# A change to a kernel

A Trainium2 kernel in Tile for eight cores. Each change is traced through the code before it is run; then its result is given, and at the end why.

## The inputs

From the reference program:

~~~python
kernel_name = 'mk_adaln_d1_jaxref_r2_8eb56f'
_drawn_inputs = setup_float32
def setup_float32(seed: int=0):
    np.random.seed(seed)
    _w = jnp.asarray
    def _L0_attn_setup():
        import jax, jax.numpy as jnp
        import numpy as np
        DIM = 512
        EPS = 1e-12
        def _rmsnorm(x, gamma):
            norm = jnp.sqrt(jnp.sum(x * x, axis=-1, keepdims=True))
            scale = jnp.asarray(np.sqrt(x.shape[-1]), x.dtype)
            return x / jnp.maximum(norm, EPS) * scale * gamma
        key = jax.random.key(0)
        k1, k2, k3 = jax.random.split(key, 3)
        b, n, d = (2, 2048, DIM)
        x = jax.random.normal(k1, (b, n, d), dtype=jnp.float32)
        w_qkva = jax.random.normal(k2, (3 * d, d), dtype=jnp.float32) * (1.0 / np.sqrt(d))
        gamma = jnp.ones((d,), dtype=jnp.float32)
        return {'x': x, 'gamma': gamma, 'w_qkva': w_qkva}
    _L0_attn_in = _L0_attn_setup()
    def _L0_ffn_setup():
        import jax, jax.numpy as jnp
        import numpy as np
        K = 2
        CAP_FACTOR = 1.25
        key = jax.random.key(0)
        ks = jax.random.split(key, 6)
        B, T, C, H, E = (8, 1024, 512, 2048, 8)
        return {'x': jax.random.normal(ks[0], (B, T, C), dtype=jnp.float32), 'Wr': jax.random.normal(ks[1], (C, E), dtype=jnp.float32) * 0.02, 'W1': jax.random.normal(ks[2], (E, C, H), dtype=jnp.float32) * 0.02, 'b1': jax.random.normal(ks[3], (E, H), dtype=jnp.float32) * 0.02, 'W2': jax.random.normal(ks[4], (E, H, C), dtype=jnp.float32) * 0.02, 'b2': jax.random.normal(ks[5], (E, C), dtype=jnp.float32) * 0.02}
    _L0_ffn_in = _L0_ffn_setup()
    _L0_c = _w((lambda *s: np.random.randn(*s).astype(np.float32) * 0.05)(4, 512))
    _L0_wmod = _w((lambda *s: np.random.randn(*s).astype(np.float32) * 0.05)(512, 6 * 512) * 512 ** (-0.5))
    _d = {'L0_attn_x': _L0_attn_in['x'], 'L0_attn_gamma': _L0_attn_in['gamma'], 'L0_attn_w_qkva': _L0_attn_in['w_qkva'], 'L0_ffn_Wr': _L0_ffn_in['Wr'], 'L0_ffn_W1': _L0_ffn_in['W1'], 'L0_ffn_b1': _L0_ffn_in['b1'], 'L0_ffn_W2': _L0_ffn_in['W2'], 'L0_ffn_b2': _L0_ffn_in['b2'], 'L0_c': _L0_c, 'L0_wmod': _L0_wmod}
    _x0 = _d['L0_attn_x']
    _d['L0_attn_x'] = jax.random.normal(jax.random.fold_in(jax.random.key(0), 1), (4, 2048, 512), dtype=_x0.dtype)
    del _x0
    return _d
def setup_float32(seed=0):
    import zlib
    import numpy as np
    out = dict(_drawn_inputs(seed))
    spreads = {'L0_attn_gamma': (1.0, 0.2)}
    factors = {'L0_ffn_Wr': 4.154,
     'L0_ffn_W1': 4.39,
     'L0_ffn_b1': 8.0,
     'L0_ffn_W2': 3.63,
     'L0_ffn_b2': 26.619}
    for name, (base, spread) in spreads.items():
        noise = np.random.default_rng([zlib.crc32(name.encode()), seed]).standard_normal(out[name].shape)
        drawn = base * np.exp(spread * noise) if base else spread * noise
        out[name] = jnp.asarray(drawn.astype(out[name].dtype))
    for name, factor in factors.items():
        out[name] = (out[name] * factor).astype(out[name].dtype)
    return out
def setup_inputs():
    return {k: jnp.asarray(v).astype(jnp.bfloat16) for k, v in setup_float32(0).items()}
~~~

## The kernel

This version passes the check below.

~~~python
import numpy as np
import concourse.bass as bass
from concourse import mybir
from concourse.libnrt import PhysicalAddress, logical_to_physical_core_id
from concourse.replica_groups import get_dma_mask_from_physical
F32 = mybir.dt.float32
F16 = mybir.dt.float16
BF16 = mybir.dt.bfloat16
I32 = mybir.dt.int32
ACT = mybir.ActivationFunctionType
ALU = mybir.AluOpType
AX = mybir.AxisListType
NB, T, D, E, H, CAP = 4, 2048, 512, 8, 2048, 320
NC = 8
TL = T // NC
SP = 107
NS = 3 * SP
ALL = ("core_a", "core_b", "hbm")
def input_shard_spec():
    return {
        "L0_attn_x": (None, ALL, None),
        "L0_ffn_W1": (ALL, None, None),
        "L0_ffn_b1": (ALL, None),
        "L0_ffn_W2": (ALL, None, None),
        "L0_ffn_b2": (ALL, None),
    }
def _tables():
    p = np.arange(128)
    t = np.arange(TL)
    f16, f32 = np.float16, np.float32
    r = np.arange(8)
    h128 = np.zeros((128, 128 + 2 * TL), f16)
    h128[:, 0:128] = np.eye(128)
    for j in range(2):
        h128[:, 128 + j * TL : 128 + (j + 1) * TL] = 2 * p[:, None] + j <= t[None, :]
    f128 = np.zeros((128, 128 + 8 + 8 + 3), f32)
    f128[:, 0:128] = np.eye(128)
    f128[:, 128:136] = r * NS - 1.0
    f128[:, 136:144] = -1e-6 * r
    f128[:SP, 144:147] = 3 * np.arange(SP)[:, None] + np.arange(3)[None, :]
    f8 = np.broadcast_to((3 * np.arange(SP)[None, :] + np.arange(3)[:, None]).reshape(1, NS), (8, NS)).astype(f32).copy()
    h8 = np.zeros((8, 17), f16)
    h8[:, 0:8] = r[:, None] < r[None, :]
    h8[:, 8:16] = r[:, None] <= r[None, :]
    h8[:, 16] = 256.0 * r
    core = np.zeros((8, 128, 104), f32)
    for c in range(8):
        m = np.zeros((8, 8), f32)
        m[:, 0:4] = ((r > 0) & (r < c))[:, None]
        m[:, 4:8] = (r < c)[:, None]
        n = np.zeros((4, 8), f32)
        n[:] = (r > 0) & (r >= c)
        core[c, :, 0:64] = m.reshape(64)
        core[c, :, 64:96] = n.reshape(32)
        core[c, :, 96:104] = r < c
    return dict(h128=h128, f128=f128, f8=f8, h8=h8, core=core)
def kernel(tc, ins, outs):
    nc = tc.nc
    V, S, G, PE = nc.vector, nc.scalar, nc.gpsimd, nc.tensor
    out = outs[0]
    x_in, gamma, wqkva = ins["L0_attn_x"], ins["L0_attn_gamma"], ins["L0_attn_w_qkva"]
    wr_in, w1_in, b1_in = ins["L0_ffn_Wr"], ins["L0_ffn_W1"], ins["L0_ffn_b1"]
    w2_in, b2_in, c_in, wmod_in = ins["L0_ffn_W2"], ins["L0_ffn_b2"], ins["L0_c"], ins["L0_wmod"]
    tb = {k: nc.inline_tensor(v, name="tbl_" + k) for k, v in _tables().items()}
    Xd = [nc.dram_tensor(f"xd{b}", [8, 128, 1024], F16) for b in range(NB)]
    Yd = [nc.dram_tensor(f"yd{b}", [8, SP, 3 * D], BF16) for b in range(NB)]
    with (
        tc.sbuf_pool(name="const", bufs=1) as K,
        tc.sbuf_pool(name="work", bufs=2) as W,
        tc.psum_pool(name="psum", bufs=2) as P,
    ):
        ev = [K.tile([64, 128], F32, name=f"ev{b}") for b in range(NB)]
        incs = [K.tile([8, TL], F16, name=f"inc{b}") for b in range(NB)]
        tots = [K.tile([8, 8], F32, name=f"tots{b}") for b in range(NB)]
        Ob = [K.tile([128, 7, 1024], BF16, name=f"Ob{i}") for i in range(2)]
        shared = [z[:] for z in ev + incs + tots + Ob] + [z[:] for z in Xd + Yd]
        pid = nc.sync.partition_id()
        xt = [K.tile([128, 2, D], BF16, name=f"x{b}") for b in range(NB)]
        def load(name, shape, dt, src, **kw):
            t_ = K.tile(shape, dt, name=name, **kw)
            nc.sync.dma_start(out=t_[:], in_=src)
            return t_
        def loadx(b):
            nc.sync.dma_start(out=xt[b][:], in_=x_in[b].rearrange("(p j) d -> p j d", j=2))
        wraw = K.tile([128, 12, D], BF16, name="wraw", tag="w2")
        wqv = wqkva.rearrange("(m p) d -> p m d", p=128)
        def loadw(g):
            nc.sync.dma_start(out=wraw[:, 4 * g : 4 * g + 4, :], in_=wqv[:, 4 * g : 4 * g + 4, :])
        crow = load("crow", [4, D], BF16, c_in[:, :])
        id16t = load("id16", [128, 128], F16, tb["h128"][:, 0:128])
        wmv = wmod_in.rearrange("(k p) n -> p k n", p=128)
        wma = K.tile([128, 4, 1024], BF16, name="wma", tag="h1")
        nc.sync.dma_start(out=wma[:], in_=wmv[:, :, 0:1024])
        loadx(0)
        loadw(2)
        gT0 = load("gT0", [128, 4], BF16, gamma.rearrange("(k p) -> p k", p=128))
        loadw(1)
        loadw(0)
        loadx(1)
        f128 = load("f128", [128, 147], F32, tb["f128"][:, :])
        wmb = K.tile([128, 4, 2048], BF16, name="wmb", tag="w1")
        nc.sync.dma_start(out=wmb[:], in_=wmv[:, :, 1024:3072])
        wr0 = load("wr0", [128, 4, 8], BF16, wr_in.rearrange("(k p) e -> p k e", p=128))
        coret = K.tile([128, 104], F32, name="coret")
        nc.sync.dma_start(out=coret[:], in_=tb["core"][bass.ds(pid, 1), :, :].rearrange("o p f -> (o p) f"))
        loadx(2)
        Ut = load("U", [128, 2 * TL], F16, tb["h128"][:, 128:])
        f8 = load("f8", [8, NS], F32, tb["f8"][:, :])
        h8 = load("h8", [8, 17], F16, tb["h8"][:, :])
        b1T0 = load("b1T0", [128, 16], BF16, b1_in[0].rearrange("(k p) -> p k", p=128))
        b2T0 = load("b2T0", [128, 4], BF16, b2_in[0].rearrange("(k p) -> p k", p=128))
        loadx(3)
        id16, U = id16t[:], Ut[:].rearrange("p (j t) -> p j t", j=2)
        ident, rowadd, tie, slotv = f128[:, 0:128], f128[:, 128:136], f128[:, 136:144], f128[0:SP, 144:147]
        cM = coret[:, 0:64].rearrange("p (r i) -> p r i", r=8)
        cN = coret[:, 64:96].rearrange("p (i r) -> p i r", i=4)
        cB = coret[:, 96:104]
        ones32 = K.tile([128, 128], F32, name="ones32")
        zeros = K.tile([128, TL], F32, name="zeros")
        mhalf = K.tile([128, 2], F32, name="mhalf")
        idb = K.tile([128, 128], BF16, name="idb")
        gT = K.tile([128, 4], F32, name="gT")
        G.memset(mhalf[:], -0.5)
        G.memset(ones32[:], 1.0)
        G.memset(zeros[:], 0.0)
        dz = K.tile([128, 512], BF16, name="dz", tag="dz")
        V.memset(dz[:], 0.0)
        scT = K.tile([128, 4, 4], F16, name="scT")
        scB = K.tile([128, 4, 4, 128], F16, name="scB")
        modT = K.tile([128, 24, 4], F32, name="modT")
        Abc = K.tile([128, NB, D], F16, name="Abc", tag="Abc")
        Sbc = K.tile([128, NB, D], F16, name="Sbc", tag="Sbc")
        wT = K.tile([128, 4, 3 * D], F16, name="wT")
        gaT = K.tile([128, 4, 4], F32, name="gaT")
        gbT = K.tile([128, 4, 4], F32, name="gbT")
        gbb = K.tile([128, 4, 4], F32, name="gbb")
        A2s = K.tile([128, 4, 4], F32, name="A2s")
        b1T = K.tile([128, 16], F32, name="b1T")
        b2T = K.tile([128, 4], F32, name="b2T")
        wrf = K.tile([128, 4, NB, 8], F32, name="wrf")
        wx = K.tile([128, 4, NB, 2, 8], F16, name="wx")
        wg = K.tile([128, 4, NB, 2, 8], F16, name="wg")
        wsum = K.tile([128, NB, 8], F32, name="wsum")
        cst = K.tile([128, NB, 8], F32, name="cst")
        x1 = [K.tile([128, 2, D], F16, name=f"x1_{b}") for b in range(NB)]
        st = [dict() for _ in range(NB)]
        def warm(n):
            pz = P.tile([128, 512], F32, name="pz", tag="mm", bufs=4)
            for _ in range(n):
                PE.matmul(pz[:], dz[:, 0:128], dz[:], start=True, stop=True)
        def silu_c():
            sig = K.tile([4, D], F32, name="sigc")
            S.activation(sig[:], crow[:], ACT.Sigmoid)
            V.tensor_copy(idb[:], id16)
            sc = K.tile([4, D], F16, name="sc")
            V.tensor_tensor(sc[:], crow[:], sig[:], ALU.mult)
            pt = P.tile([128, 4, 4], F16, name="tpc", tag="sm")
            for k in range(4):
                PE.transpose(pt[:, k, :], sc[:, k * 128 : (k + 1) * 128], id16[0:4, 0:4])
            V.tensor_copy(scT[:], pt[:])
            V.tensor_copy(scB[:], scT[:].unsqueeze(3).to_broadcast([128, 4, 4, 128]))
            V.tensor_copy(gT[:], gT0[:])
        def modbc(b):
            for n in range(2):
                pm = P.tile([128, D], F32, name="pmb", tag="mm", bufs=4)
                for k in range(4):
                    PE.matmul(pm[:], scB[:, k, b, :], wma[:, k, n * D : (n + 1) * D], start=k == 0, stop=k == 3)
                if n == 0:
                    S.copy(Sbc[:, b, :], pm[:])
                else:
                    S.activation(Abc[:, b, :], pm[:], ACT.Identity, bias=ones32[:, 0:1])
        def w_transposes(g):
            for h in range(2):
                pw = P.tile([128, 2, 4, 128], BF16, name="pw", tag="tp")
                for i in range(2):
                    k = 2 * h + i
                    for m in range(4):
                        PE.transpose(pw[:, i, m, :], wraw[:, 4 * g + m, k * 128 : (k + 1) * 128], idb[:])
                for i in range(2):
                    k = 2 * h + i
                    dst, src = wT[:, k, g * D : (g + 1) * D], pw[:, i].rearrange("p m c -> p (m c)")
                    if i or g == 0:
                        S.activation(dst, src, ACT.Copy, scale=gT[:, k : k + 1])
                    else:
                        V.tensor_scalar(dst, src, gT[:, k : k + 1], None, ALU.mult)
        def mod2():
            pm = P.tile([128, 16, 4], F32, name="pm", tag="sm")
            for m in range(16):
                for k in range(4):
                    PE.matmul(pm[:, m, :], wmb[:, k, m * 128 : (m + 1) * 128], scT[:, k, :], start=k == 0, stop=k == 3)
            S.copy(modT[:, 8:24, :], pm[:])
            yield
            sgn = W.tile([128, 4, 4], F32, name="sgn")
            V.tensor_scalar(sgn[:], modT[:, 8:12, :], 0.0, 2.0, ALU.is_ge, ALU.mult)
            mag = W.tile([128, 4, 4], F32, name="mag")
            V.scalar_tensor_tensor(mag[:], modT[:, 8:12, :], -1.0, modT[:, 8:12, :], ALU.mult, ALU.max)
            V.tensor_scalar(mag[:], mag[:], 0.25, None, ALU.max)
            V.scalar_tensor_tensor(gaT[:], sgn[:], -1.0, mag[:], ALU.add, ALU.mult)
            V.tensor_scalar(A2s[:], modT[:, 16:20, :], 1.0, None, ALU.add)
            bc = [128, 4, NB, 8]
            wrb = wr0[:].unsqueeze(2).to_broadcast(bc)
            V.tensor_tensor(wrf[:], wrb, A2s[:].unsqueeze(3).to_broadcast(bc), ALU.mult)
            V.tensor_copy(wx[:, :, :, 0, :], wrf[:])
            V.tensor_tensor(wx[:, :, :, 1, :], wrf[:], wx[:, :, :, 0, :], ALU.subtract)
            wgf = K.tile(bc, F32, name="wgf")
            V.tensor_tensor(wgf[:], wrf[:], gaT[:].unsqueeze(3).to_broadcast(bc), ALU.mult)
            V.tensor_copy(wg[:, :, :, 0, :], wgf[:])
            V.tensor_tensor(wg[:, :, :, 1, :], wgf[:], wg[:, :, :, 0, :], ALU.subtract)
            wsb = K.tile(bc, F32, name="wsb")
            G.tensor_tensor(wsb[:], wrb, modT[:, 12:16, :].unsqueeze(3).to_broadcast(bc), ALU.mult)
            sgb = W.tile([128, 4, 4], F32, name="sgb")
            G.tensor_scalar(sgb[:], modT[:, 20:24, :], 0.0, 2.0, ALU.is_ge, ALU.mult)
            G.tensor_scalar(sgb[:], sgb[:], -1.0, None, ALU.add)
            mgb = W.tile([128, 4, 4], F32, name="mgb")
            G.tensor_tensor(mgb[:], sgb[:], modT[:, 20:24, :], ALU.mult)
            G.tensor_scalar(mgb[:], mgb[:], 0.25, None, ALU.max)
            G.tensor_tensor(gbT[:], sgb[:], mgb[:], ALU.mult)
            G.tensor_copy(b1T[:], b1T0[:])
            G.tensor_copy(b2T[:], b2T0[:])
            G.tensor_tensor(gbb[:], gbT[:], b2T[:].unsqueeze(2).to_broadcast([128, 4, 4]), ALU.mult)
            yield
            pc = P.tile([128, 2, NB, 8], F32, name="pc", tag="sm")
            for n, src in enumerate((wrf, wsb)):
                for k in range(4):
                    PE.matmul(pc[:, n], ones32[:], src[:, k], start=k == 0, stop=k == 3)
            S.copy(wsum[:], pc[:, 0])
            V.tensor_tensor(cst[:], pc[:, 1], tie.unsqueeze(1).to_broadcast([128, NB, 8]), ALU.add)
        def s1(b):
            src = xt[b]
            bs = W.tile([128, 2, 6], F32, name="bs")
            mv = W.tile([128, 2, 2], F32, name="mv")
            for j in range(2):
                V.bn_stats(bs[:, j, :], src[:, j, :])
            for j in range(2):
                V.bn_aggr(mv[:, j, :], bs[:, j, :])
            ve = W.tile([128, 2], F32, name="ve")
            V.tensor_scalar(ve[:], mv[:, :, 1], 1e-5, None, ALU.add)
            rs = W.tile([128, 2], F32, name="rs")
            G.tensor_tensor(rs[:], ve[:], mhalf[:], ALU.pow)
            yield
            nm = W.tile([128, 2], F32, name="nm")
            V.scalar_tensor_tensor(nm[:], mv[:, :, 0], -1.0, rs[:], ALU.mult, ALU.mult)
            h = W.tile([128, 2, D], F16, name="h")
            for j in range(2):
                V.tensor_scalar(h[:, j, :], src[:, j, :], rs[:, j : j + 1], nm[:, j : j + 1], ALU.mult, ALU.add)
            sq = W.tile([128, D], BF16, name="sq", bufs=1)
            n2 = W.tile([128, 2], F32, name="n2")
            for j in range(2):
                V.tensor_tensor(h[:, j, :], h[:, j, :], Abc[:, b, :], ALU.mult)
                V.tensor_tensor(h[:, j, :], h[:, j, :], Sbc[:, b, :], ALU.add)
                S.activation(sq[:], h[:, j, :], ACT.Square, accum_out=n2[:, j : j + 1])
            yield
            nx = W.tile([128, 2], F32, name="nx")
            V.tensor_scalar(nx[:], n2[:], 1e-24, None, ALU.max)
            rn = W.tile([128, 2], F32, name="rn")
            G.tensor_tensor(rn[:], nx[:], mhalf[:], ALU.pow)
            yield
            tp = P.tile([128, 4, 2, 128], F16, name="tp1", tag="tp")
            for j in range(2):
                V.tensor_scalar(h[:, j, :], h[:, j, :], rn[:, j : j + 1], float(np.sqrt(512.0)), ALU.mult, ALU.mult)
                for k in range(4):
                    PE.transpose(tp[:, k, j, :], h[:, j, k * 128 : (k + 1) * 128], id16)
            hn = W.tile([128, 4, TL], F16, name="hn")
            S.copy(hn[:].rearrange("q k (p j) -> q k j p", j=2), tp[:])
            st[b]["hn"] = hn
            yield
        def s1x(b):
            tp = P.tile([128, 4, 2, 128], BF16, name="tpx", tag="tp")
            for j in range(2):
                for k in range(4):
                    PE.transpose(tp[:, k, j, :], xt[b][:, j, k * 128 : (k + 1) * 128], idb[:])
            xT = W.tile([128, 4, 2, 128], BF16, name="xT")
            S.copy(xT[:], tp[:])
            st[b]["xT"] = xT
        def s2(b):
            hn = st[b]["hn"]
            a = W.tile([128, 4, TL], F32, name="a", bufs=1)
            loc = W.tile([128, 4, TL], F16, name="loc")
            pr = W.tile([128, 4, TL], F16, name="pr")
            q = W.tile([128, 4, TL], F16, name="q")
            def mm(dst, m):
                for k in range(4):
                    PE.matmul(dst, wT[:, k, m * 128 : (m + 1) * 128], hn[:, k, :], start=k == 0, stop=k == 3)
            for k in range(4):
                pm = P.tile([128, 2, TL], F32, name="pak", tag="mm", bufs=4)
                mm(pm[:, 0, :], 8 + k)
                mm(pm[:, 1, :], 4 + k)
                S.activation(a[:, k, :], pm[:, 0, :], ACT.Sigmoid)
                V.tensor_tensor_scan(loc[:, k, :], a[:, k, :], pm[:, 1, :], 0.0, ALU.mult, ALU.add)
                V.tensor_tensor_scan(pr[:, k, :], a[:, k, :], zeros[:], 1.0, ALU.mult, ALU.add)
                yield
            mk = W.tile([128, 8], F32, name="mk")
            V.tensor_copy(mk[:, 0:4], pr[:, :, TL - 1])
            V.tensor_copy(mk[:, 4:8], loc[:, :, TL - 1])
            pk = P.tile([8, 128], F32, name="pk", tag="sm")
            PE.transpose(pk[:], mk[:], ident)
            msg = W.tile([8, 128], F32, name="msg")
            V.tensor_copy(msg[:], pk[:])
            send(b, 0, ev[b][:], msg[:], repeat="R i c -> S (R i) c")
            yield
            for h in range(2):
                pm = P.tile([128, 2, TL], F32, name="pq", tag="mm", bufs=4)
                mm(pm[:, 0, :], 2 * h)
                mm(pm[:, 1, :], 2 * h + 1)
                S.copy(q[:, 2 * h : 2 * h + 2, :], pm[:])
            yield
            ql = W.tile([128, 4, TL], F16, name="ql")
            qp = W.tile([128, 4, TL], F16, name="qp")
            V.tensor_tensor(ql[:], q[:], loc[:], ALU.mult)
            V.tensor_tensor(qp[:], q[:], pr[:], ALU.mult)
            st[b].update(ql=ql, qp=qp)
            yield
        def s3(b):
            ql, qp, xT = st[b]["ql"], st[b]["qp"], st[b]["xT"]
            qlj = ql[:].rearrange("c k (p j) -> c k j p", j=2)
            qpj = qp[:].rearrange("c k (p j) -> c k j p", j=2)
            dga = W.tile([128, 4, 128], F16, name="dga")
            for k in range(4):
                V.tensor_scalar(dga[:, k, :], id16, gaT[:, k, b : b + 1], None, ALU.mult)
            pl = P.tile([128, 2, 16], F32, name="pl", tag="sm")
            px = []
            for j in range(2):
                p_ = P.tile([128, D], F32, name="px", tag="mm", bufs=4)
                px.append(p_)
                PE.matmul(p_[:], idb[:], xt[b][:, j, :], start=True, stop=False)
                for k in range(4):
                    PE.matmul(p_[:, k * 128 : (k + 1) * 128], qlj[:, k, j, :], dga[:, k, :], start=False, stop=False)
            yield
            recv(b, 0, ev[b][:])
            ct = P.tile([128, 8, 8], F32, name="ct", tag="sm")
            PE.transpose(ct[:].rearrange("p r i -> p (r i)"), ev[b][:], ident[0:64, 0:64])
            cm = W.tile([128, 8, 8], F32, name="cm")
            V.tensor_tensor(cm[:].rearrange("p i r -> p r i"), ct[:], cM, ALU.mult)
            V.tensor_tensor(cm[:, 0:4], cm[:, 0:4], cN, ALU.add)
            sc9 = W.tile([128, 4, 8], F32, name="sc9")
            V.tensor_tensor_scan(
                sc9[:].rearrange("p k r -> p (k r)"), cm[:, 0:4].rearrange("p k r -> p (k r)"), cm[:, 4:8].rearrange("p k r -> p (k r)"), 0.0, ALU.mult, ALU.add
            )
            gc = W.tile([128, 4], F32, name="gc")
            V.tensor_tensor(gc[:], sc9[:, :, 7], gaT[:, :, b], ALU.mult)
            dgc = W.tile([128, 4, 128], F16, name="dgc")
            for k in range(4):
                V.tensor_scalar(dgc[:, k, :], id16, gc[:, k : k + 1], None, ALU.mult)
            wc = W.tile([128, 4, 8], F16, name="wc")
            V.tensor_tensor(wc[:], wrf[:, :, b, :], gc[:].unsqueeze(2).to_broadcast([128, 4, 8]), ALU.mult)
            for j in range(2):
                for k in range(4):
                    PE.matmul(px[j][:, k * 128 : (k + 1) * 128], qpj[:, k, j, :], dgc[:, k, :], start=False, stop=k == 3)
            for j in range(2):
                for k in range(4):
                    PE.matmul(pl[:, j, :], xT[:, k, j, :], wx[:, k, b].rearrange("p h e -> p (h e)"), start=k == 0, stop=False)
                for k in range(4):
                    PE.matmul(pl[:, j, :], qlj[:, k, j, :], wg[:, k, b].rearrange("p h e -> p (h e)"), start=False, stop=False)
                for k in range(4):
                    PE.matmul(pl[:, j, 0:8], qpj[:, k, j, :], wc[:, k, :], start=False, stop=k == 3)
            yield
            bs = W.tile([128, 2, 6], F32, name="bs")
            mv = W.tile([128, 2, 2], F32, name="mv")
            for j in range(2):
                V.bn_stats(bs[:, j, :], px[j][:])
            for j in range(2):
                V.bn_aggr(mv[:, j, :], bs[:, j, :])
            ve = W.tile([128, 2], F32, name="ve")
            V.tensor_scalar(ve[:], mv[:, :, 1], 1e-5, None, ALU.add)
            rs = W.tile([128, 2], F32, name="rs")
            G.tensor_tensor(rs[:], ve[:], mhalf[:], ALU.pow)
            nm = W.tile([128, 2], F32, name="nm")
            V.tensor_scalar(nm[:], mv[:, :, 0], -1.0, None, ALU.mult)
            lr = W.tile([128, 2, 8], F32, name="lr")
            V.tensor_copy(lr[:], pl[:, :, 8:16])
            V.tensor_tensor(lr[:], pl[:, :, 0:8], lr[:], ALU.add)
            for j in range(2):
                V.scalar_tensor_tensor(lr[:, j, :], wsum[:, b, :], nm[:, j : j + 1], lr[:, j, :], ALU.mult, ALU.add)
            yield
            nmr = W.tile([128, 2], F32, name="nmr")
            V.tensor_tensor(nmr[:], nm[:], rs[:], ALU.mult)
            xr = W.tile([128, 2, D], F16, name="xr")
            for j in range(2):
                S.activation(xr[:, j, :], px[j][:], ACT.Identity, bias=nmr[:, j : j + 1], scale=rs[:, j : j + 1])
            l = W.tile([128, 2, 8], F32, name="l")
            for j in range(2):
                V.scalar_tensor_tensor(l[:, j, :], lr[:, j, :], rs[:, j : j + 1], cst[:, b, :], ALU.mult, ALU.add)
            mx = W.tile([128, 2, 8], F32, name="mx")
            for j in range(2):
                V.max(mx[:, j, :], l[:, j, :])
            m1 = mx[:, :, 0:1].to_broadcast([128, 2, 8])
            m2 = mx[:, :, 1:2].to_broadcast([128, 2, 8])
            sel = K.tile([128, 2, 8], F16, name=f"sel{b}")
            V.tensor_tensor(sel[:], l[:], m2, ALU.is_ge)
            yield
            pi = P.tile([8, TL], F32, name="pi", tag="sm")
            for j in range(2):
                PE.matmul(pi[:], sel[:, j, :], U[:, j, :], start=j == 0, stop=j == 1)
            it = W.tile([8, TL], F16, name="it")
            V.tensor_copy(it[:], pi[:])
            tl = W.tile([8, 1], F32, name="tl")
            V.tensor_copy(tl[:], pi[:, TL - 1 : TL])
            send(b, 1, incs[b][:], it[:], rearrange="R S t -> S R t")
            send(b, 3, Xd[b][:], xr[:].rearrange("p j d -> p (j d)"), repeat="R p f -> S R p f")
            send(b, 2, tots[b][:], tl[:], repeat="R e c -> S e (R c)")
            for j in range(2):
                S.copy(x1[b][:, j, :], px[j][:])
            yield
            oh1 = K.tile([128, 2, 8], F32, name=f"oh1_{b}")
            V.tensor_tensor(oh1[:], l[:], m1, ALU.is_equal)
            d = W.tile([128, 2, 8], F32, name="d")
            V.tensor_tensor(d[:], l[:], m1, ALU.subtract)
            s_ = W.tile([128, 2, 8], F32, name="s_")
            S.activation(s_[:], d[:], ACT.Sigmoid)
            om = W.tile([128, 2, 8], F32, name="om")
            V.tensor_scalar(om[:], s_[:], -1.0, 1.0, ALU.mult, ALU.add)
            V.reciprocal(om[:], om[:])
            ex = W.tile([128, 2, 8], F32, name="ex")
            V.tensor_tensor(ex[:], s_[:], om[:], ALU.mult)
            z = W.tile([128, 2], F32, name="z")
            V.tensor_reduce(z[:], ex[:], AX.X, ALU.add)
            V.reciprocal(z[:], z[:])
            pe_ = K.tile([128, 2, 8], F32, name=f"prob{b}")
            V.tensor_tensor(pe_[:], ex[:], z[:].unsqueeze(2).to_broadcast([128, 2, 8]), ALU.mult)
            st[b].update(sel=sel, oh1=oh1, prob=pe_)
            yield
        def s4(b):
            inc = incs[b]
            recv(b, 1, inc[:])
            po = P.tile([8, 2], F32, name="po", tag="sm")
            for i in range(2):
                PE.matmul(po[:, i : i + 1], h8[:, 8 * i : 8 * i + 8], inc[:, TL - 1 : TL], start=True, stop=True)
            of = W.tile([8, 2], F32, name="of")
            V.tensor_copy(of[:], po[:])
            g1 = W.tile([8, NS], F32, name="g1", bufs=1)
            V.tensor_scalar(g1[:], f8[:], of[:, 1:2], None, ALU.is_ge)
            oh = W.tile([8, 3, SP], F16, name="ohr")
            V.scalar_tensor_tensor(oh[:].rearrange("p s q -> p (s q)"), f8[:], of[:, 0:1], g1[:], ALU.is_ge, ALU.subtract)
            rh = W.tile([8, 2], F16, name="rh")
            V.tensor_copy(rh[:, 0:1], of[:, 0:1])
            V.tensor_copy(rh[:, 1:2], h8[:, 16:17])
            yield
            pa = P.tile([SP, 3, 2], F32, name="pa", tag="sm")
            for s in range(3):
                PE.matmul(pa[:, s, :], oh[:, s, :], rh[:], start=True, stop=True)
            thr = W.tile([SP, 3], F32, name="thr")
            V.tensor_tensor(thr[:], slotv, pa[:, :, 0], ALU.subtract)
            bas = W.tile([SP, 3], F32, name="bas")
            V.tensor_copy(bas[:], pa[:, :, 1])
            cnt = W.tile([SP, 3], F32, name="cnt")
            jk = W.tile([SP, TL], BF16, name="jk", bufs=1)
            pb = P.tile([SP, 3, TL], F32, name="pb", tag="mm2", bufs=1) if False else None
            for s in range(3):
                pb = P.tile([SP, TL], F32, name="pb", tag="tp")
                PE.matmul(pb[:], oh[:, s, :], inc[:], start=True, stop=True)
                V.tensor_scalar(jk[:], pb[:], thr[:, s : s + 1], 0.0, ALU.is_le, ALU.add, accum_out=cnt[:, s : s + 1])
            tk = W.tile([SP, 3], F32, name="tk")
            V.tensor_tensor(tk[:], cnt[:], bas[:], ALU.add)
            ix = W.tile([SP, 3], I32, name="ix")
            V.tensor_scalar(ix[:], tk[:], float(T - 1), None, ALU.min)
            recv(b, 3, Xd[b][:])
            xg = W.tile([SP, 3, D], F16, name="xg")
            rows = Xd[b][:].rearrange("r p (j d) -> (r p j) d", j=2)
            for s in range(3):
                G.indirect_dma_start(xg[:, s, :], None, rows, bass.IndirectOffsetOnAxis(ap=ix[:, s : s + 1], axis=0))
            st[b]["xg"] = xg
            yield
        def s4b(b):
            xg = st[b]["xg"]
            hT = W.tile([128, 4, NS], BF16, name="hT")
            for h in range(2):
                tp = P.tile([128, 2, 324], F16, name="tp3", tag="tp")
                for i in range(2):
                    k = 2 * h + i
                    for s in range(3):
                        PE.transpose(tp[:, i, s * 108 : s * 108 + SP], xg[:, s, k * 128 : (k + 1) * 128], id16[0:SP, 0:SP])
                for i in range(2):
                    k = 2 * h + i
                    V.tensor_scalar(
                        hT[:, k, :].rearrange("c (s q) -> c s q", s=3),
                        tp[:, i].rearrange("c (s q) -> c s q", s=3)[:, :, 0:SP],
                        A2s[:, k, b : b + 1],
                        modT[:, 12 + k, b : b + 1],
                        ALU.mult,
                        ALU.add,
                    )
            st[b]["hT"] = hT
            yield
        def s5(b):
            hT = st[b]["hT"]
            h1 = K.tile([128, 16, NS], BF16, name="h1", tag="h1")
            for m in range(16):
                ph = P.tile([128, NS], F32, name="ph", tag="mm", bufs=4)
                for k in range(4):
                    PE.matmul(ph[:], w1[:, k, m * 128 : (m + 1) * 128], hT[:, k, :], start=k == 0, stop=k == 3)
                S.activation(h1[:, m, :], ph[:], ACT.Relu, bias=b1T[:, m : m + 1])
                yield
            yT = W.tile([128, 4, NS], BF16, name="yT", bufs=1)
            for c in range(4):
                py = P.tile([128, NS], F32, name="py", tag="mm", bufs=4)
                for k in range(16):
                    PE.matmul(py[:], w2[:, k, c * 128 : (c + 1) * 128], h1[:, k, :], start=k == 0, stop=k == 15)
                    if k % 4 == 3 and k < 15:
                        yield
                S.activation(yT[:, c, :], py[:], ACT.Identity, bias=gbb[:, c, b : b + 1], scale=gbT[:, c, b : b + 1])
                yield
            st[b]["yT"] = yT
        def s5b(b):
            yT = st[b]["yT"]
            ys = W.tile([SP, 3, D], BF16, name="ys")
            for s in range(3):
                tp = P.tile([SP, 4, 128], BF16, name="tp4", tag="tp")
                for c in range(4):
                    PE.transpose(tp[:, c, :], yT[:, c, s * SP : (s + 1) * SP], idb[:])
                (V.tensor_copy if s == 1 else S.copy)(ys[:, s, :], tp[:].rearrange("p c d -> p (c d)"))
            send(b, 4, Yd[b][:], ys[:].rearrange("p s d -> p (s d)"), repeat="R p f -> S R p f")
            if b >= 2:
                dep = mybir.DependencyInfo(mybir.DependencyClass.Sync, mybir.DependencyReason.DATA)
                tc.add_manual_dep(cc.last_trigger.ins, st[b - 2]["od"].ins.name, dep, reason="out buffer free")
            yield
        def s6(b):
            recv(b, 2, tots[b][:])
            om_ = W.tile([8, 8], F32, name="offm")
            V.tensor_tensor(om_[:], tots[b][:], cB[0:8, :], ALU.mult)
            o1 = W.tile([8, 1], F32, name="o1")
            V.tensor_reduce(o1[:], om_[:], AX.X, ALU.add)
            dg8 = W.tile([8, 8], F32, name="dg8")
            V.tensor_scalar(dg8[:], ident[0:8, 0:8], o1[:], None, ALU.mult)
            yield
            pp = P.tile([128, 2, 8], F32, name="pp", tag="sm")
            sel, oh1, prob = st[b]["sel"], st[b]["oh1"], st[b]["prob"]
            for j in range(2):
                for i in range(2):
                    PE.matmul(pp[:, j, :], U[:, i, :].rearrange("q (p j) -> q j p", j=2)[:, j, :], sel[:, i, :], start=i == 0, stop=False)
                PE.matmul(pp[:, j, :], ones32[0:8, :], dg8[:], start=False, stop=True)
            yield
            ke = W.tile([128, 2, 8], F32, name="ke")
            V.tensor_scalar(ke[:], pp[:], float(CAP), None, ALU.is_le)
            ro = W.tile([128, 2, 8], F32, name="ro")
            V.tensor_tensor(ro[:], pp[:], rowadd.unsqueeze(1).to_broadcast([128, 2, 8]), ALU.add)
            mk = W.tile([128, 2, 2, 8], F32, name="mk2")
            V.tensor_tensor(mk[:, 0], oh1[:], ke[:], ALU.mult)
            V.tensor_tensor(mk[:, 1], sel[:], ke[:], ALU.mult)
            V.tensor_tensor(mk[:, 1], mk[:, 1], mk[:, 0], ALU.subtract)
            tmp = W.tile([128, 2, 2, 8], F32, name="tmp2")
            V.tensor_tensor(tmp[:], mk[:], ro[:].unsqueeze(1).to_broadcast([128, 2, 2, 8]), ALU.mult)
            fi = W.tile([128, 2, 2], F32, name="fi")
            V.tensor_reduce(fi[:], tmp[:], AX.X, ALU.add)
            ci = K.tile([128, 2, 2], I32, name=f"ci{b}")
            V.tensor_copy(ci[:], fi[:])
            tmp3 = W.tile([128, 2, 2, 8], F32, name="tmp3")
            V.tensor_tensor(tmp3[:], mk[:], prob[:].unsqueeze(1).to_broadcast([128, 2, 2, 8]), ALU.mult)
            wt = K.tile([128, 2, 2], F32, name=f"wt{b}")
            V.tensor_reduce(wt[:], tmp3[:], AX.X, ALU.add)
            st[b].update(ci=ci, wt=wt)
            yield
        def s7(b):
            ci, wt = st[b]["ci"], st[b]["wt"]
            recv(b, 4, Yd[b][:])
            yrows = Yd[b][:].rearrange("r p (s d) -> (r p s) d", s=3)
            ob = K.tile([128, 2, D], BF16, name="ob", tag="Sbc")
            yg = K.tile([128, 2, 2, D], BF16, name="yg", tag="Abc")
            for j in range(2):
                for i in range(2):
                    G.indirect_dma_start(yg[:, j, i, :], None, yrows, bass.IndirectOffsetOnAxis(ap=ci[:, i, j : j + 1], axis=0))
            yield
            for j in range(2):
                V.scalar_tensor_tensor(x1[b][:, j, :], yg[:, j, 0, :], wt[:, 0, j : j + 1], x1[b][:, j, :], ALU.mult, ALU.add)
                V.scalar_tensor_tensor(ob[:, j, :], yg[:, j, 1, :], wt[:, 1, j : j + 1], x1[b][:, j, :], ALU.mult, ALU.add)
            flat = ob[:].rearrange("p j d -> p (j d)")
            ow = Ob[b % 2]
            nc.sync.dma_start(out=out[b, 0:TL].rearrange("(p j) d -> p (j d)", j=2), in_=flat)
            sem = cc.sems[6 * b + 5]
            for arm in tc.SwitchCoreId([mybir.EngineType.Pool], n=128):
                r = arm.logical % 8
                if r:
                    to = peer(arm, 0)
                    cc.remote_dma(ow[:, r - 1, :], flat, remote_sem=sem, pid=to.pnc, routing_id=to.rid, dma_engine_mask=get_dma_mask_from_physical(arm.pa.phys, to.phys))
                else:
                    n = sum(get_dma_mask_from_physical(peer(arm, q).phys, arm.pa.phys).bit_count() for q in range(1, 8))
                    cc.wait_inc(sem, n, acquire=[ow[:]])
            yield
        def peer(arm, r):
            log = arm.logical - arm.logical % 8 + r
            return PhysicalAddress.from_phys(logical_to_physical_core_id(log, arm.node_id_4), node_id=arm.node_id_4)
        def s8(b):
            od = nc.sync.dma_start(out=out[b, TL:].rearrange("(r p j) d -> p r (j d)", r=7, j=2), in_=Ob[b % 2][:])
            st[b]["od"] = od
            yield
        with (
            tc.collective(replica_groups=[list(range(8))], shared_outs=shared, sems=6 * NB) as cc,
            tc.manual_schedule(),
        ):
            incv = {}
            def send(b, i, dst, src, **kw):
                incv[b, i] = cc.remote_dma_broadcast_einops(dst, src, remote_sem=cc.sems[6 * b + i], **kw)
            def recv(b, i, dst):
                cc.wait_inc(cc.sems[6 * b + i], incv[b, i], acquire=[dst])
            gens = {}
            fns = dict(s1=s1, s2=s2, s3=s3, s4=s4, s4b=s4b, s5=s5, s5b=s5b, s6=s6, s7=s7, s8=s8)
            def adv(name, n=1):
                if name not in gens:
                    f, b = name.split(".")
                    gens[name] = fns[f](int(b))
                for _ in range(n):
                    if next(gens[name], 1) == 1:
                        return False
                return True
            def full(name):
                while adv(name):
                    pass
            def seq(*items):
                for it in items:
                    if isinstance(it, tuple):
                        adv(*it)
                    elif callable(it):
                        it()
                    else:
                        full(it)
            m2 = mod2()
            fns["s1x"] = lambda b: iter([s1x(b)])
            fns["m2"] = lambda b: m2
            fns["mb"] = lambda b: iter([modbc(b)])
            def obz(i):
                G.memset(Ob[i][:], 0.0)
            fns["obz"] = lambda b: iter([obz(b)])
            fns["wt"] = lambda b: iter([w_transposes(b)])
            fns["warm"] = lambda b: iter([warm(b)])
            def run(txt):
                for it in txt.split():
                    adv(it)
            def weave(main, txt):
                aux = [it.split(":") for it in txt.split()]
                step = 0
                while True:
                    while aux and int(aux[0][0]) <= step:
                        adv(aux.pop(0)[1])
                    if not adv(main):
                        break
                    step += 1
                for it in aux:
                    adv(it[1])
            warm(12)
            silu_c()
            run("s1.0 mb.0 warm.8 s1.0 wt.2 s1.0 wt.1 s1.0 s2.0 s2.0 s2.0 s2.0 wt.0 s1x.0 s2.0 m2.0 s2.0 m2.0 m2.0 s2.0 s3.0 mb.1 s3.0")
            w1 = load("w1", [128, 4, H], BF16, w1_in[0].rearrange("(k p) h -> p k h", p=128), tag="w1")
            w2 = load("w2", [128, 16, D], BF16, w2_in[0].rearrange("(k p) c -> p k c", p=128), tag="w2")
            run("s1.1 s3.0 obz.0 obz.1 mb.2 s3.0 s3.0 s1.1 s1.1 mb.3 s4.0 s1.1 s4.0 s2.1 s2.1 s2.1 s2.1 s3.0 s1x.1 s2.1 s4b.0")
            weave("s5.0", "0:s2.1 1:s2.1 2:s3.1 4:s3.1 5:s1.2 7:s3.1 8:s1.2 10:s3.1 11:s1.2 12:s3.1 13:s1.2 14:s2.2 15:s3.1 16:s4.1 17:s2.2 18:s4.1 19:s2.2 20:s2.2 22:s1x.2 23:s2.2 24:s2.2 25:s2.2 26:s1.3 27:s3.2 28:s4b.1")
            weave("s5.1", "0:s3.2 2:s5b.0 3:s3.2 5:s1.3 6:s3.2 8:s3.2 9:s1.3 11:s1.3 12:s4.2 14:s4.2 15:s2.3 17:s2.3 18:s2.3 20:s2.3 21:s3.2 22:s1x.3 23:s2.3 24:s6.0 25:s2.3 26:s2.3 26:s6.0 28:s4b.2 28:s6.0 29:s7.0 30:s3.3")
            weave("s5.2", "0:s3.3 2:s5b.1 3:s3.3 4:s7.0 6:s3.3 8:s3.3 9:s8.0 12:s4.3 14:s4.3 16:s6.1 17:s3.3 18:s6.1 20:s6.1 22:s7.1 26:s4b.3 28:s7.1")
            weave("s5.3", "2:s5b.2 3:s8.1 4:s6.2 5:s6.3 6:s6.2 7:s6.3 8:s6.2 9:s6.3 16:s7.2 24:s7.2 27:s8.2")
            run("s5b.3 s7.3 s7.3 s8.3")
            for name in list(gens):
                assert not adv(name), name
~~~

## The check

Each version is built for the chip and then run in the instruction-level simulator with its race detector on. The run must end, and the outputs must be finite and agree with the reference within bounds. A version can fail by a data race, a semaphore race, a deadlock, NaN or inf, wrong values, a read of memory that it has not written, or a refusal by the build. The simulator fills memory that was never written with NaN and refuses most reads of bytes that still belong to an earlier tile. Tile gives a tile its slot at its first write; tiles of one tag take their slots in the order in which the code first writes them, while other ready work may be reordered; a deadlock over slots is found when the kernel is built.

## Change 1, to the kernel above

~~~diff
--- before.py
+++ after.py
@@ -139,7 +139,6 @@
         b2T = K.tile([128, 4], F32, name="b2T")
         wrf = K.tile([128, 4, NB, 8], F32, name="wrf")
         wx = K.tile([128, 4, NB, 2, 8], F16, name="wx")
-        wg = K.tile([128, 4, NB, 2, 8], F16, name="wg")
         wsum = K.tile([128, NB, 8], F32, name="wsum")
         cst = K.tile([128, NB, 8], F32, name="cst")
         x1 = [K.tile([128, 2, D], F16, name=f"x1_{b}") for b in range(NB)]
@@ -202,10 +201,6 @@
             V.tensor_tensor(wrf[:], wrb, A2s[:].unsqueeze(3).to_broadcast(bc), ALU.mult)
             V.tensor_copy(wx[:, :, :, 0, :], wrf[:])
             V.tensor_tensor(wx[:, :, :, 1, :], wrf[:], wx[:, :, :, 0, :], ALU.subtract)
-            wgf = K.tile(bc, F32, name="wgf")
-            V.tensor_tensor(wgf[:], wrf[:], gaT[:].unsqueeze(3).to_broadcast(bc), ALU.mult)
-            V.tensor_copy(wg[:, :, :, 0, :], wgf[:])
-            V.tensor_tensor(wg[:, :, :, 1, :], wgf[:], wg[:, :, :, 0, :], ALU.subtract)
             wsb = K.tile(bc, F32, name="wsb")
             G.tensor_tensor(wsb[:], wrb, modT[:, 12:16, :].unsqueeze(3).to_broadcast(bc), ALU.mult)
             sgb = W.tile([128, 4, 4], F32, name="sgb")
@@ -242,7 +237,10 @@
             V.scalar_tensor_tensor(nm[:], mv[:, :, 0], -1.0, rs[:], ALU.mult, ALU.mult)
             h = W.tile([128, 2, D], F16, name="h")
             for j in range(2):
-                V.tensor_scalar(h[:, j, :], src[:, j, :], rs[:, j : j + 1], nm[:, j : j + 1], ALU.mult, ALU.add)
+                if b:
+                    S.activation(h[:, j, :], src[:, j, :], ACT.Identity, bias=nm[:, j : j + 1], scale=rs[:, j : j + 1])
+                else:
+                    V.tensor_scalar(h[:, j, :], src[:, j, :], rs[:, j : j + 1], nm[:, j : j + 1], ALU.mult, ALU.add)
             sq = W.tile([128, D], BF16, name="sq", bufs=1)
             n2 = W.tile([128, 2], F32, name="n2")
             for j in range(2):
@@ -302,7 +300,9 @@
                 pm = P.tile([128, 2, TL], F32, name="pq", tag="mm", bufs=4)
                 mm(pm[:, 0, :], 2 * h)
                 mm(pm[:, 1, :], 2 * h + 1)
-                S.copy(q[:, 2 * h : 2 * h + 2, :], pm[:])
+                for i in range(2):
+                    k = 2 * h + i
+                    S.activation(q[:, k, :], pm[:, i, :], ACT.Copy, scale=gaT[:, k, b : b + 1])
             yield
             ql = W.tile([128, 4, TL], F16, name="ql")
             qp = W.tile([128, 4, TL], F16, name="qp")
@@ -314,9 +314,6 @@
             ql, qp, xT = st[b]["ql"], st[b]["qp"], st[b]["xT"]
             qlj = ql[:].rearrange("c k (p j) -> c k j p", j=2)
             qpj = qp[:].rearrange("c k (p j) -> c k j p", j=2)
-            dga = W.tile([128, 4, 128], F16, name="dga")
-            for k in range(4):
-                V.tensor_scalar(dga[:, k, :], id16, gaT[:, k, b : b + 1], None, ALU.mult)
             pl = P.tile([128, 2, 16], F32, name="pl", tag="sm")
             px = []
             for j in range(2):
@@ -324,7 +321,7 @@
                 px.append(p_)
                 PE.matmul(p_[:], idb[:], xt[b][:, j, :], start=True, stop=False)
                 for k in range(4):
-                    PE.matmul(p_[:, k * 128 : (k + 1) * 128], qlj[:, k, j, :], dga[:, k, :], start=False, stop=False)
+                    PE.matmul(p_[:, k * 128 : (k + 1) * 128], qlj[:, k, j, :], id16, start=False, stop=False)
             yield
             recv(b, 0, ev[b][:])
             ct = P.tile([128, 8, 8], F32, name="ct", tag="sm")
@@ -336,13 +333,13 @@
             V.tensor_tensor_scan(
                 sc9[:].rearrange("p k r -> p (k r)"), cm[:, 0:4].rearrange("p k r -> p (k r)"), cm[:, 4:8].rearrange("p k r -> p (k r)"), 0.0, ALU.mult, ALU.add
             )
-            gc = W.tile([128, 4], F32, name="gc")
-            V.tensor_tensor(gc[:], sc9[:, :, 7], gaT[:, :, b], ALU.mult)
+            gc = sc9[:, :, 7]
             dgc = W.tile([128, 4, 128], F16, name="dgc")
             for k in range(4):
-                V.tensor_scalar(dgc[:, k, :], id16, gc[:, k : k + 1], None, ALU.mult)
+                V.tensor_scalar(dgc[:, k, :], id16, sc9[:, k, 7:8], None, ALU.mult)
             wc = W.tile([128, 4, 8], F16, name="wc")
-            V.tensor_tensor(wc[:], wrf[:, :, b, :], gc[:].unsqueeze(2).to_broadcast([128, 4, 8]), ALU.mult)
+            V.tensor_tensor(wc[:], wrf[:, :, b, :], gc.unsqueeze(2).to_broadcast([128, 4, 8]), ALU.mult)
+            yield
             for j in range(2):
                 for k in range(4):
                     PE.matmul(px[j][:, k * 128 : (k + 1) * 128], qpj[:, k, j, :], dgc[:, k, :], start=False, stop=k == 3)
@@ -350,7 +347,7 @@
                 for k in range(4):
                     PE.matmul(pl[:, j, :], xT[:, k, j, :], wx[:, k, b].rearrange("p h e -> p (h e)"), start=k == 0, stop=False)
                 for k in range(4):
-                    PE.matmul(pl[:, j, :], qlj[:, k, j, :], wg[:, k, b].rearrange("p h e -> p (h e)"), start=False, stop=False)
+                    PE.matmul(pl[:, j, :], qlj[:, k, j, :], wx[:, k, b].rearrange("p h e -> p (h e)"), start=False, stop=False)
                 for k in range(4):
                     PE.matmul(pl[:, j, 0:8], qpj[:, k, j, :], wc[:, k, :], start=False, stop=k == 3)
             yield
@@ -444,9 +441,8 @@
             V.tensor_copy(bas[:], pa[:, :, 1])
             cnt = W.tile([SP, 3], F32, name="cnt")
             jk = W.tile([SP, TL], BF16, name="jk", bufs=1)
-            pb = P.tile([SP, 3, TL], F32, name="pb", tag="mm2", bufs=1) if False else None
             for s in range(3):
-                pb = P.tile([SP, TL], F32, name="pb", tag="tp")
+                pb = P.tile([SP, TL], F32, name="pb", tag="sm" if s == 2 else "tp")
                 PE.matmul(pb[:], oh[:, s, :], inc[:], start=True, stop=True)
                 V.tensor_scalar(jk[:], pb[:], thr[:, s : s + 1], 0.0, ALU.is_le, ALU.add, accum_out=cnt[:, s : s + 1])
             tk = W.tile([SP, 3], F32, name="tk")
@@ -471,14 +467,13 @@
                         PE.transpose(tp[:, i, s * 108 : s * 108 + SP], xg[:, s, k * 128 : (k + 1) * 128], id16[0:SP, 0:SP])
                 for i in range(2):
                     k = 2 * h + i
-                    V.tensor_scalar(
-                        hT[:, k, :].rearrange("c (s q) -> c s q", s=3),
-                        tp[:, i].rearrange("c (s q) -> c s q", s=3)[:, :, 0:SP],
-                        A2s[:, k, b : b + 1],
-                        modT[:, 12 + k, b : b + 1],
-                        ALU.mult,
-                        ALU.add,
-                    )
+                    dst = hT[:, k, :].rearrange("c (s q) -> c s q", s=3)
+                    src = tp[:, i].rearrange("c (s q) -> c s q", s=3)[:, :, 0:SP]
+                    sc_, bi = A2s[:, k, b : b + 1], modT[:, 12 + k, b : b + 1]
+                    if i:
+                        S.activation(dst, src, ACT.Identity, bias=bi, scale=sc_)
+                    else:
+                        V.tensor_scalar(dst, src, sc_, bi, ALU.mult, ALU.add)
             st[b]["hT"] = hT
             yield
         def s5(b):
@@ -509,9 +504,9 @@
                     PE.transpose(tp[:, c, :], yT[:, c, s * SP : (s + 1) * SP], idb[:])
                 (V.tensor_copy if s == 1 else S.copy)(ys[:, s, :], tp[:].rearrange("p c d -> p (c d)"))
             send(b, 4, Yd[b][:], ys[:].rearrange("p s d -> p (s d)"), repeat="R p f -> S R p f")
-            if b >= 2:
-                dep = mybir.DependencyInfo(mybir.DependencyClass.Sync, mybir.DependencyReason.DATA)
-                tc.add_manual_dep(cc.last_trigger.ins, st[b - 2]["od"].ins.name, dep, reason="out buffer free")
+            dep = mybir.DependencyInfo(mybir.DependencyClass.Sync, mybir.DependencyReason.DATA)
+            free = st[b - 2]["od"] if b >= 2 else st[b]["ob0"]
+            tc.add_manual_dep(cc.last_trigger.ins, free.ins.name, dep, reason="out buffer free")
             yield
         def s6(b):
             recv(b, 2, tots[b][:])
@@ -617,7 +612,7 @@
             fns["m2"] = lambda b: m2
             fns["mb"] = lambda b: iter([modbc(b)])
             def obz(i):
-                G.memset(Ob[i][:], 0.0)
+                st[i]["ob0"] = nc.sync.dma_start(out=Ob[i][:].rearrange("p r f -> p (r f)"), in_=w1_in[0].rearrange("(p r) h -> p (r h)", r=4)[:, 0:7168])
             fns["obz"] = lambda b: iter([obz(b)])
             fns["wt"] = lambda b: iter([w_transposes(b)])
             fns["warm"] = lambda b: iter([warm(b)])
@@ -637,14 +632,14 @@
                     adv(it[1])
             warm(12)
             silu_c()
-            run("s1.0 mb.0 warm.8 s1.0 wt.2 s1.0 wt.1 s1.0 s2.0 s2.0 s2.0 s2.0 wt.0 s1x.0 s2.0 m2.0 s2.0 m2.0 m2.0 s2.0 s3.0 mb.1 s3.0")
+            run("s1.0 mb.0 warm.8 s1.0 wt.2 s1.0 warm.6 wt.1 warm.3 s1.0 warm.5 s2.0 s2.0 s2.0 s2.0 wt.0 s1x.0 s2.0 m2.0 m2.0 s2.0 m2.0 s2.0 s3.0 s1.1 s3.0 s3.0")
             w1 = load("w1", [128, 4, H], BF16, w1_in[0].rearrange("(k p) h -> p k h", p=128), tag="w1")
             w2 = load("w2", [128, 16, D], BF16, w2_in[0].rearrange("(k p) c -> p k c", p=128), tag="w2")
-            run("s1.1 s3.0 obz.0 obz.1 mb.2 s3.0 s3.0 s1.1 s1.1 mb.3 s4.0 s1.1 s4.0 s2.1 s2.1 s2.1 s2.1 s3.0 s1x.1 s2.1 s4b.0")
-            weave("s5.0", "0:s2.1 1:s2.1 2:s3.1 4:s3.1 5:s1.2 7:s3.1 8:s1.2 10:s3.1 11:s1.2 12:s3.1 13:s1.2 14:s2.2 15:s3.1 16:s4.1 17:s2.2 18:s4.1 19:s2.2 20:s2.2 22:s1x.2 23:s2.2 24:s2.2 25:s2.2 26:s1.3 27:s3.2 28:s4b.1")
-            weave("s5.1", "0:s3.2 2:s5b.0 3:s3.2 5:s1.3 6:s3.2 8:s3.2 9:s1.3 11:s1.3 12:s4.2 14:s4.2 15:s2.3 17:s2.3 18:s2.3 20:s2.3 21:s3.2 22:s1x.3 23:s2.3 24:s6.0 25:s2.3 26:s2.3 26:s6.0 28:s4b.2 28:s6.0 29:s7.0 30:s3.3")
-            weave("s5.2", "0:s3.3 2:s5b.1 3:s3.3 4:s7.0 6:s3.3 8:s3.3 9:s8.0 12:s4.3 14:s4.3 16:s6.1 17:s3.3 18:s6.1 20:s6.1 22:s7.1 26:s4b.3 28:s7.1")
-            weave("s5.3", "2:s5b.2 3:s8.1 4:s6.2 5:s6.3 6:s6.2 7:s6.3 8:s6.2 9:s6.3 16:s7.2 24:s7.2 27:s8.2")
+            run("mb.1 s3.0 s1.1 s3.0 s3.0 s1.1 mb.2 s1.1 s4.0 s2.1 s2.1 s4.0 s2.1 s2.1 s2.1 mb.3 s2.1 s2.1 s1x.1 s3.1 s3.0 s4b.0")
+            weave("s5.0", "0:s3.1 1:obz.0 1:obz.1 2:s1.2 3:s3.1 5:s3.1 8:s1.2 10:s3.1 12:s3.1 13:s1.2 15:s1.2 16:s4.1 18:s2.2 20:s4.1 21:s2.2 22:s2.2 23:s2.2 24:s1x.2 27:s2.2 28:s3.1 29:s2.2 30:s4b.1 31:s2.2")
+            weave("s5.1", "0:s3.2 2:s5b.0 3:s3.2 5:s1.3 6:s3.2 8:s3.2 11:s1.3 13:s3.2 15:s3.2 16:s1.3 18:s1.3 19:s4.2 21:s2.3 23:s4.2 24:s2.3 25:s2.3 26:s2.3 26:s1x.3 27:s6.0 29:s2.3 29:s6.0 30:s3.2 30:s2.3 31:s4b.2 31:s2.3 31:s6.0")
+            weave("s5.2", "0:s3.3 2:s5b.1 3:s3.3 4:s7.0 6:s3.3 8:s3.3 11:s7.0 13:s3.3 15:s3.3 16:s8.0 18:s6.1 19:s4.3 20:s6.1 22:s4.3 23:s6.1 24:s7.1 25:s3.3 31:s4b.3 31:s7.1")
+            weave("s5.3", "2:s5b.2 3:s8.1 4:s6.2 6:s6.2 8:s6.2 9:s6.3 11:s6.3 13:s6.3 16:s7.2 24:s7.2 28:s8.2")
             run("s5b.3 s7.3 s7.3 s8.3")
             for name in list(gens):
                 assert not adv(name), name
~~~

### Trace

1. Hunks in order.
 - `wg` and `wgf` are removed from const and `mod2`.
 - `s1` normalises on ScalarE for b≥1.
 - `s2` puts `gaT` into `q`.
 - `s3` loses `dga`, uses `id16` and `wx`, makes `gc` a view of `sc9`, and gains a `yield`.
 - `s4` puts the third `pb` in PSUM tag "sm".
 - `s4b` splits its two evacuations over VectorE and ScalarE.
 - `s5b` adds a manual dependency for b=0 and 1, through `st[b]["ob0"]`.
 - `obz` becomes a DMA from `w1_in`.
 - The schedule strings are rewritten.

2. Is the algebra the same? Before, px received ql·diag(ga) + qp·diag(carry·ga). Now `q` is ga·q, so ql and qp both carry ga, and the moving operands are `id16` and diag(`sc9[:, k, 7:8]`). For the router, ql·(wrf·ga) becomes (ga·ql)·wx, and `wc` = wrf·carry meets a qp that holds ga. Both agree. ga has magnitude at least 0.25 (`ALU.max` with 0.25), so fp16 loses little. The hi/lo split remains in `wx`.

3. Is `gaT` written before its moved read? The first run has, after the fifth `s2.0`, `m2.0 m2.0 s2.0`. The second `m2.0` writes `gaT`, and the sixth `s2.0` holds the `ACT.Copy, scale=gaT[...]`. The writer comes first, and `wrf` and `wx` are written in that same stage. No use of `wg`, `dga` or `gc[:]` is left.

4. Advance counts. `s3` now yields 7 times.
 - s3.0: 3 in the first run, 4 in the second.
 - s3.1: 1 in the run, then steps 0, 3, 5, 10, 12, 28.
 - s3.2: steps 0, 3, 6, 8, 13, 15, 30.
 - s3.3: steps 0, 3, 6, 8, 13, 15, 25.

 Each is 7. `s2` yields 7: s2.1 has 7 in the run, s2.2 has 18, 21, 22, 23, 27, 29, 31, and s2.3 has 21, 24, 25, 26, 29, 30, 31. `s1` has 4 each, `s4` 2, `s6` 3, `s7` 2. `s5` yields 16 + 4·4 = 32, so step 31 is reached, and the 33rd call sets `yT`. The closing `assert not adv(name)` holds. `warm.8`, `.6`, `.3` and `.5` are distinct keys.

5. Are producers before consumers?
 - `mb.1` precedes the second s1.1; `mb.2` and `mb.3` are in the run, before steps 8 and 11 of their users.
 - s1x.1 precedes s3.1; s1x.2 at 24 and s1x.3 at 26 precede the next weave's s3.
 - The sends for `s4` are in s3's sixth stage: s3.0 before `s4.0`, 12 before 16, 15 before 19, 15 before 19.
 - s6.0 ends at 31 of s5.1, and s7.0 starts in s5.2. s6.1 ends at 23, s7.1 starts at 24. s6.3 runs after s3.3's last stage at 25.

 Every `incv` and `st` entry exists when read.

6. PSUM tag "mm", 4 banks. A px pair lives from stage 1 to the `x1` copies in stage 6. s3.0's pair ends before `s3.1` starts in the run. s3.1's ends at step 12, before s2.2 starts at 18. s3.2's ends at 15, before s2.3 at 21. During a pair's life `ph` or `modbc` has two banks, and each tile there is freed by its own ScalarE read. No two pairs overlap.

7. PSUM tag "sm", 2 banks. `pl` is first written in stage 3 and read in stage 4, with nothing else of that tag between. The tight place is s5.2: `pp` is written at 20 and read at 23, while s4.3 at 22 needs `pa` and the third `pb`. Can that lock? `pb` can take the bank of `pa`, whose readers `thr` and `bas` come before the loop on VectorE and depend only on matmuls already issued. With slots taken from the free pool, the third `pb` need not wait for `pp`, so no cycle forms.

8. Work tags shared by s1 and s3 ("rs", "nm", "mv", "ve", "bs"; 2 slots). In s5.0 the s1.2 `rs` lives 2 to 8 and the s3.1 one 5 to 10. In s5.1 they live 5 to 11 and 8 to 13. At the start, s1.1's and s3.0's overlap. Never more than two. `dgc` and `wc` now cross a yield, one live copy at a time. `yT`, with one slot, is read at step 2 and rewritten from step 16 on.

9. Tags "h1", "w1", "w2", "Sbc", "Abc". `wma` has its last reader in `mb.3`, before s5.0 writes `h1`. `wmb` is read by the first `m2.0`, and `wraw` by `wt.0`, both in run one, before the loads. Sbc and Abc are last read by s1.3 at step 11 of s5.1, and `ob` and `yg` come in s5.2.

10. The new `obz`. `w1_in[0]` is [512, 2048], and `(p r) h` with r=4 gives [128, 8192], contiguous per partition; 0:7168 matches 7·1024, and both sides are bf16. Cores other than 0 later send this finite data out through `s8`, where zeros went before; the checked result cannot have been those zeros, since the passing version wrote them too. On core 0 the seven remote writes fill rows 0 to 6, all of `Ob`.

11. Can a remote write into core 0's `Ob[0]` meet the unfinished fill? A core sends in s7.0 only after `recv(0, 4, ...)`, which counts core 0's s5b.0 broadcast. That trigger now has a Sync dependency on `st[0]["ob0"]`, so it waits for the fill's completion, which is what the Trainium skill's DMA page asks for (only the full completion increment orders a DMA). `st[1]["ob0"]` does likewise for b=1, and `st[b - 2]["od"]` still covers b=2 and 3: s8.0 at step 16 of s5.2 and s8.1 at step 3 of s5.3 precede s5b.2... but s8.1 comes after step 2.

12. Correction of that ordering: s5b.2 needs only s8.0, and s5b.3, in the final run, needs s8.1. Both are recorded in time. `obz` at step 1 of s5.0 precedes s5b.0 as well.

13. Operands. ScalarE takes `[128,1]` fp32 scale and bias, and may read fp16 from PSUM; its output here is SBUF bf16. In `s4b` VectorE and ScalarE read one bank of `tp`. The skill's PSUM page calls that a collision if simultaneous, but both reads are of one tile, where Tile orders two engines on one bank. `gc.unsqueeze(2)` acts on an access pattern. SBUF use shrinks.

14. Cross-core waits: on every core each send comes before its recv in the code, and the new dependencies wait on local DMAs that wait for nothing remote. No cycle.

15. Weighing: no fault is found. The riskiest new access is the DMA fill of `Ob` against the remote writes; `tc.add_manual_dep(cc.last_trigger.ins, free.ins.name, ...)` closes it. The bank squeeze at steps 20 to 23 of s5.2 is the remaining doubt. The forecast is a pass.

Verdict before the run: it passes the check (chance of passing: 87 in 100).

### Result

The version passed the check.

## Why change 1 passed

A near version read memory that it had not written, or went out of bounds:

~~~text
concourse.bass_interp.WorkerFailure: Worker process crashed during simulation: 2 (exit code 1), 3 (exit code 1), 4 (exit code 1), 5 (exit code 1), 6 (exit code 1), 7 (exit code 1), 8 (exit code 1)
Worker 2 raised RuntimeError: Attempt to read data for sbuf tensor Ob0_115 (id: 18) accessed memory that's uninitialized
(The other workers' errors are in this exception's `raised`, and on stderr.)
~~~

From that version to this one (the hunks that bear on the fault; 10 others are left out):

~~~diff
--- before.py
+++ after.py
@@ -510,7 +505,7 @@
                 (V.tensor_copy if s == 1 else S.copy)(ys[:, s, :], tp[:].rearrange("p c d -> p (c d)"))
             send(b, 4, Yd[b][:], ys[:].rearrange("p s d -> p (s d)"), repeat="R p f -> S R p f")
-            if b >= 2:
-                dep = mybir.DependencyInfo(mybir.DependencyClass.Sync, mybir.DependencyReason.DATA)
-                tc.add_manual_dep(cc.last_trigger.ins, st[b - 2]["od"].ins.name, dep, reason="out buffer free")
+            dep = mybir.DependencyInfo(mybir.DependencyClass.Sync, mybir.DependencyReason.DATA)
+            free = st[b - 2]["od"] if b >= 2 else st[b]["ob0"]
+            tc.add_manual_dep(cc.last_trigger.ins, free.ins.name, dep, reason="out buffer free")
             yield
         def s6(b):
@@ -618,5 +613,5 @@
             fns["mb"] = lambda b: iter([modbc(b)])
             def obz(i):
-                G.memset(Ob[i][:], 0.0)
+                st[i]["ob0"] = nc.sync.dma_start(out=Ob[i][:].rearrange("p r f -> p (r f)"), in_=w1_in[0].rearrange("(p r) h -> p (r h)", r=4)[:, 0:7168])
             fns["obz"] = lambda b: iter([obz(b)])
             fns["wt"] = lambda b: iter([w_transposes(b)])
@@ -638,12 +633,12 @@
             warm(12)
             silu_c()
-            run("s1.0 mb.0 warm.8 s1.0 wt.2 s1.0 wt.1 s1.0 s2.0 s2.0 s2.0 s2.0 wt.0 s1x.0 s2.0 m2.0 s2.0 m2.0 m2.0 s2.0 s3.0 mb.1 s3.0")
+            run("s1.0 mb.0 warm.8 s1.0 wt.2 s1.0 warm.6 wt.1 warm.3 s1.0 warm.5 s2.0 s2.0 s2.0 s2.0 wt.0 s1x.0 s2.0 m2.0 m2.0 s2.0 m2.0 s2.0 s3.0 s1.1 s3.0 s3.0")
             w1 = load("w1", [128, 4, H], BF16, w1_in[0].rearrange("(k p) h -> p k h", p=128), tag="w1")
             w2 = load("w2", [128, 16, D], BF16, w2_in[0].rearrange("(k p) c -> p k c", p=128), tag="w2")
-            run("s1.1 s3.0 mb.2 s3.0 s3.0 s1.1 s1.1 mb.3 s4.0 s1.1 s4.0 s2.1 s2.1 s2.1 s2.1 s3.0 s1x.1 s2.1 s4b.0")
-            weave("s5.0", "0:s2.1 1:s2.1 2:s3.1 4:s3.1 5:s1.2 7:s3.1 8:s1.2 10:s3.1 11:s1.2 12:s3.1 13:s1.2 14:s2.2 15:s3.1 16:s4.1 17:s2.2 18:s4.1 19:s2.2 20:s2.2 22:s1x.2 23:s2.2 24:s2.2 25:s2.2 26:s1.3 27:s3.2 28:s4b.1")
-            weave("s5.1", "0:s3.2 2:s5b.0 3:s3.2 5:s1.3 6:s3.2 8:s3.2 9:s1.3 11:s1.3 12:s4.2 14:s4.2 15:s2.3 17:s2.3 18:s2.3 20:s2.3 21:s3.2 22:s1x.3 23:s2.3 24:s6.0 25:s2.3 26:s2.3 26:s6.0 28:s4b.2 28:s6.0 29:s7.0 30:s3.3")
-            weave("s5.2", "0:s3.3 2:s5b.1 3:s3.3 4:s7.0 6:s3.3 8:s3.3 9:s8.0 12:s4.3 14:s4.3 16:s6.1 17:s3.3 18:s6.1 20:s6.1 22:s7.1 26:s4b.3 28:s7.1")
-            weave("s5.3", "2:s5b.2 3:s8.1 4:s6.2 5:s6.3 6:s6.2 7:s6.3 8:s6.2 9:s6.3 16:s7.2 24:s7.2 27:s8.2")
+            run("mb.1 s3.0 s1.1 s3.0 s3.0 s1.1 mb.2 s1.1 s4.0 s2.1 s2.1 s4.0 s2.1 s2.1 s2.1 mb.3 s2.1 s2.1 s1x.1 s3.1 s3.0 s4b.0")
+            weave("s5.0", "0:s3.1 1:obz.0 1:obz.1 2:s1.2 3:s3.1 5:s3.1 8:s1.2 10:s3.1 12:s3.1 13:s1.2 15:s1.2 16:s4.1 18:s2.2 20:s4.1 21:s2.2 22:s2.2 23:s2.2 24:s1x.2 27:s2.2 28:s3.1 29:s2.2 30:s4b.1 31:s2.2")
+            weave("s5.1", "0:s3.2 2:s5b.0 3:s3.2 5:s1.3 6:s3.2 8:s3.2 11:s1.3 13:s3.2 15:s3.2 16:s1.3 18:s1.3 19:s4.2 21:s2.3 23:s4.2 24:s2.3 25:s2.3 26:s2.3 26:s1x.3 27:s6.0 29:s2.3 29:s6.0 30:s3.2 30:s2.3 31:s4b.2 31:s2.3 31:s6.0")
+            weave("s5.2", "0:s3.3 2:s5b.1 3:s3.3 4:s7.0 6:s3.3 8:s3.3 11:s7.0 13:s3.3 15:s3.3 16:s8.0 18:s6.1 19:s4.3 20:s6.1 22:s4.3 23:s6.1 24:s7.1 25:s3.3 31:s4b.3 31:s7.1")
+            weave("s5.3", "2:s5b.2 3:s8.1 4:s6.2 6:s6.2 8:s6.2 9:s6.3 11:s6.3 13:s6.3 16:s7.2 24:s7.2 28:s8.2")
             run("s5b.3 s7.3 s7.3 s8.3")
             for name in list(gens):
~~~

The place most easily broken is `Ob` on the seven cores that receive nothing into it. In `s7` a core with nonzero `r` only sends; rows 0 to 6 of `Ob` arrive where `r` is 0. Yet `s8` runs on every core and reads all of `Ob[b % 2]`, so something local must write it first.

In this version `1:obz.0 1:obz.1` in `weave("s5.0", ...)` does that: `obz` fills 7·1024 columns per partition from `w1_in[0]`, before `s8.0`.

The near version still defined `obz` with `G.memset(Ob[i][:], 0.0)`, but its schedule strings never named it. Workers 2 to 8 crashed, and worker 2 names `Ob0_115` as uninitialized. The message does not name the reader, but the `dma_start` in `s8` is the only line that reads `Ob`. Worker 1, absent from the list, is likely the receiving core. The rule comes from the check and this message: a version can fail by a read of memory that it has not written.

The fill also needs order against remote writes on the receiving core. `tc.add_manual_dep` makes its s5b.0 and s5b.1 triggers wait for `ob0`. Senders' `flat` derives from `Yd`, acquired in `s7` on a count that includes that broadcast. No version with this DMA fill and without the dependency is shown; the starting kernel, which fills `Ob` with `G.memset`, has none for b=0 and 1 and passes.

On a chip. No chip run of this version is shown, and a pass in the simulator leaves that open.

The trace in hindsight. The forecast was right. Steps 10 to 12 decided it: the fill reaches `s8` on the sending cores, covers all 7168 columns, and is ordered before remote writes by `ob0`.

Step 8 is false in "rewritten from step 16 on": step 16 starts the matmuls of c=0, and the first `S.activation` into `yT` comes in the 20th advance, at step 19. Step 11 claims that s8.0 and s8.1 "precede s5b.2"; s8.1 is at step 3 of s5.3, after s5b.2 at step 2. The same step doubts it, and step 12 corrects it: s5b.3 is the one that needs s8.1.

The doubt left open in step 15, the "sm" banks at steps 20 to 23 of s5.2, is settled by the build and run.

To carry over. Where a collective's buffer is filled remotely on one core but read by every core, check that the schedule really calls its local fill, and that the fill completes before whatever lets the remote writes start.
